# A change to a kernel

A Trainium2 kernel in raw Bass. Each change is traced through the code before it is run; then its result is given, and at the end why.

## The inputs

From the reference program:

~~~python
kernel_name = 'mk_decoder_postln_d4_seqx_r8_3918d8'
~~~

The reference program's inputs, by name, type and shape:

~~~text
x: float32 [8, 128, 256]
ctx_2048: float32 [8, 128, 256]
mask_BxS2_bk0: bool [8, 128]
L0_attn_w_qkv: float32 [3072, 256]
L0_attn_w_proj: float32 [256, 2048]
L0_xattn_Wq: float32 [512, 256]
L0_xattn_Wk: float32 [256, 64]
L0_xattn_Wv: float32 [256, 64]
L0_xattn_Wsk: float32 [256, 64]
L0_xattn_Wsv: float32 [256, 64]
L0_xattn_Wo: float32 [256, 256]
L0_ffn_weight: float32 [256, 256]
L0_ffn_lora_A: float32 [8, 16, 256]
L0_ffn_lora_B: float32 [8, 256, 16]
L0_ffn_router_w: float32 [8, 256]
L1_attn_Wq: float32 [256, 2048]
L1_attn_Wk: float32 [256, 2048]
L1_attn_Wv: float32 [256, 2048]
L1_attn_Wo: float32 [2048, 256]
L1_attn_lambda_init: float32 [16]
L1_xattn_gamma: float32 []
L1_ffn_gate_w: float32 [32, 256]
L1_ffn_Wg: float32 [32, 256, 96]
L1_ffn_Wu: float32 [32, 256, 96]
L1_ffn_Wd: float32 [32, 96, 256]
L1_ffn_cWg: float32 [16, 256, 128]
L1_ffn_cWu: float32 [16, 256, 128]
L1_ffn_cWd: float32 [16, 128, 256]
L2_attn_Wq: float32 [256, 256]
L2_attn_bq: float32 [256]
L2_attn_Wk: float32 [256, 256]
L2_attn_bk: float32 [256]
L2_attn_Wv: float32 [256, 256]
L2_attn_bv: float32 [256]
L2_attn_Wo: float32 [256, 256]
L2_attn_bo: float32 [256]
L2_xattn_w: float32 [256]
L2_xattn_u: float32 [256]
L2_ffn_Wg: float32 [16, 256]
L2_ffn_W1: float32 [16, 176, 256]
L2_ffn_W2: float32 [16, 256, 176]
L2_ffn_W3: float32 [16, 176, 256]
L2_ffn_W1s: float32 [352, 256]
L2_ffn_W2s: float32 [256, 352]
L2_ffn_W3s: float32 [352, 256]
L3_attn_in_proj_w: float32 [256, 1024]
L3_attn_conv_w: float32 [512, 1, 4]
L3_attn_conv_b: float32 [512]
L3_attn_x_proj_w: float32 [512, 160]
L3_attn_dt_proj_w: float32 [128, 512]
L3_attn_dt_proj_b: float32 [512]
L3_attn_out_proj_w: float32 [512, 256]
L3_attn_A_log: float32 [512, 16]
L3_attn_D_param: float32 [512]
L3_ffn_gate_w: float32 [8, 256]
L3_ffn_w1: float32 [8, 128, 256]
L3_ffn_w2: float32 [8, 256, 128]
L3_ffn_w3: float32 [8, 128, 256]
L3_ffn_sw1: float32 [128, 256]
L3_ffn_sw2: float32 [256, 128]
L3_ffn_sw3: float32 [128, 256]
~~~

## The kernel

This version passes the check below. Parts that the changes do not touch are left out, as marked.

~~~python
from collections import namedtuple
from contextlib import ExitStack
import numpy as np
import concourse.bass as bass
from concourse import mybir
F32 = mybir.dt.float32
F32R = mybir.dt.float32r
BF16 = mybir.dt.bfloat16
U16 = mybir.dt.uint16
I32 = mybir.dt.int32
U8 = mybir.dt.uint8
ALU = mybir.AluOpType
# ... lines 13 to 17 left out
SLOTW = 4096
LAYERS = (0, 1, 2, 3, 4, 5, 6, 7, 8, 9, 10, 11)
SM = {}
SMN = 0
for _n, _w in (("r0", 16), ("r1", 64), ("r2", 32), ("r3", 16), ("lam", 16), ("gam", 1), ("bq", 2), ("bqr", 2), ("bk", 2),
               ("bkr", 2), ("bv", 256), ("bo", 256), ("w", 2), ("u", 2), ("cw", 16), ("cb", 4), ("db", 4), ("al", 64),
               ("dp", 4)):
# ... lines 25 to 28 left out
for _n, _w in (("id", 128), ("bm16", 8), ("cos", 128), ("sin", 128), ("lowq", 1), ("lowk", 1)):
# ... lines 30 to 33 left out
for _n, _w in (("idb", 128), ("m0", 512), ("mc", 512)):
    CB[_n] = (CBN, CBN + _w)
    CBN += _w
# ... lines 37 to 43 stand in the diff
RBN = 0
for _n, _w in (("tri", 128), ("ones", 128), ("region", 32)):
# ... lines 46 to 52 stand in the diff
def constants():
    p = np.arange(128)
    cf = np.zeros((128, CFN), np.float32)
# ... lines 56 to 90 left out
            sel[32 * part + np.minimum((128 * i + f) // 176, 16), 56 + i, f] = 1.0
# ... lines 92 to 102 stand in the diff
    return cf, bits(cb), al.reshape(128, 4096), bits(sel.reshape(128, NSEL * 128)), rf, bits(rb)
# ... lines 104 to 109 left out
SEG = ((0, 64), (64, 128), (192, 160), (352, 160))
# ... lines 111 to 123 stand in the diff
    def at(self, n):
        return self.sem, (self.base + n if n > 0 else 0)
class Engine:
    def __init__(self, e, sem):
        self.e, self.sem, self.n, self.seen = e, sem, 0, {}
    def wait_ge(self, sem, value):
        if value > self.seen.get(sem, 0):
            self.seen[sem] = value
            self.e.wait_ge(sem, value)
    def up(self):
        self.n += 1
        return 1
    def settle(self):
        self.wait_ge(self.sem, self.n)
# ... lines 138 to 141 left out
    def tt(self, o, a, b, op):
        return self.e.tensor_tensor(o, a, b, op)
    def ts(self, o, a, s1, op0, s2=None, op1=None):
        if op1 is None:
            return self.e.tensor_scalar(o, a, s1, None, op0)
        return self.e.tensor_scalar(o, a, s1, s2, op0, op1)
    def st3(self, o, a, s, b, op0, op1):
        return self.e.scalar_tensor_tensor(out=o, in0=a, scalar=s, in1=b, op0=op0, op1=op1)
    def red(self, o, i, op, negate=None):
        return self.e.tensor_reduce(o, i, AX, op, negate=negate)
    def scan(self, o, a, b, initial, op0, op1):
        return self.e.tensor_tensor_scan(o, a, b, initial, op0, op1)
def build(nc, A, out):
    with ExitStack() as ctx:
        def sb(name, shape, dt=F32):
# ... lines 157 to 163 stand in the diff
        CT = sb("CT", [128, 2, 1024])
        sm = sb("sm", [128, SMN])
        cf = sb("cf", [128, CFN])
        cb = sb("cb", [128, CBN], BF16)
        CR = sb("CR", [128, NSEL * 128], BF16)
# ... lines 169 to 172 left out
        with nc.sbuf_tensor("WL", [128, 32 * LW], F32) as WL:
            pass
        W = sb("W", [128, 3, SLOTW])
        AR0 = sb("AR0", [128, 11312])
        with nc.sbuf_tensor("AR1", [128, 12288], F32) as AR1:
            pass
        with nc.sbuf_tensor("R1", [128, 12288], F32R) as R1:
            pass
        with nc.sbuf_tensor("R2", [128, 7168], F32R) as R2:
            with nc.sbuf_tensor("AR2", [128, 5120], F32) as AR2:
                pass
        banks = [ctx.enter_context(nc.psum_tensor(f"ps{i}", [128, 512], F32))[:, :] for i in range(8)]
        class Room:
            def __init__(self, *regions):
                self.left = [[t, 0, size] for t, size in regions]
            def take(self, n, dt=F32):
                w = n if dt != BF16 else (n + 1) // 2
                for r in self.left:
                    if r[1] + w <= r[2]:
                        a = r[0][:, r[1]:r[1] + w]
                        r[1] += w
                        return a.bitcast(dt) if dt == BF16 else a
                raise ValueError("no room")
            def ring(self, k, n):
                return [self.take(n) for _ in range(k)]
# ... lines 198 to 214 left out
        s_k = [sem(f"s_k{i}") for i in range(3)]
# ... lines 216 to 224 stand in the diff
        def smc(n):
# ... lines 226 to 234 left out
        def tp(e, o, i):
            n = i.shape[0]
            return e.e.transpose(o, i, ident[0:n, 0:n])
# ... lines 238 to 245 left out
        first_chunk = {}
# ... lines 247 to 250 left out
        released = {}
        def chunk(k):
            return W[:, k % 3, 0:sizes[k]]
        def loaded(k):
            return s_w[k % 3], 16 * (k // 3 + 1)
        Ends = namedtuple("Ends", "added aggr rstd normed xturned xt")
        N = {}
# ... lines 258 to 278 left out
        def dve_add(e, l, b, src, base=None, scalar=None):
# ... lines 280 to 289 left out
        def pool_rstd(e, l, b):
            e.wait_ge(*N[l].aggr.at(b + 1))
            e.ts(rs[:, b:b + 1], mv[:, b, 1:2], 1e-5, ALU.add).then_inc(e.sem, e.up())
            e.settle()
            e.tt(rs[:, b:b + 1], rs[:, b:b + 1], half[:, b:b + 1], ALU.pow).then_inc(N[l].rstd.sem, 1)
# ... lines 295 to 341 left out
        def pe_turn(e, E, T, n=4):
# ... lines 343 to 968 left out
                def copy(j):
                    e.wait_ge(*T.turned.at(j + 1))
                    e.wait_ge(*T.valued.at(j // 2 - 1))
                    e.e.copy(self.P[j % 4], banks[(4, 6)[j % 2]]).then_inc(T.copied.sem, 1)
# ... lines 973 to 1479 left out
            def pe_rank(self, e, b):
                e.wait_ge(*layers[1].T.biased.at(64))
                e.wait_ge(*self.T.weighted.at(b))
                need_xt(e, self.l, b)
                k = banks[2][:, 0:128]
                e.mm(k, XT[:, 0, tok(b)], self.wa[:, 0, :], True, False)
                e.mm(k, XT[:, 1, tok(b)], self.wa[:, 1, :], False, True).then_inc(self.T.ranked.sem, 1)
# ... lines 1487 to 1606 left out
        class ColumnAttention:
# ... lines 1608 to 1650 left out
            def pe(self, e):
                T, l = self.T, self.l
                need_room(e, l)
                for v in range(42):
# ... lines 1655 to 1666 left out
                    if v % 4 == 1 and v >= 13:
                        layers[5].pe_need_bank(e, v // 4 - 3)
# ... lines 1669 to 1678 stand in the diff
            def dve_max(self, e, i):
                T = self.T
                e.wait_ge(*T.scored.at(i // 2 + 1))
                e.wait_ge(*T.exped.at(i - 3))
                e.red(self.m[i % 4][:, 0:2], self.score_bank(i).rearrange("p (h w) -> p h w", h=2), ALU.max,
                      negate=True).then_inc(T.maxed.sem, 1)
            def dve(self, e):
                T, l = self.T, self.l
                need_room(e, l)
                for i in range(2, 83):
# ... lines 1689 to 1691 left out
                    if 0 <= b < 8:
# ... lines 1693 to 1706 stand in the diff
                    s = slice(64 * r, 64 * (r + 1))
                    e.wait_ge(*T.lifted.at(b + 1))
                    e.e.reciprocal(OS[:, s], OS[:, s]).then_inc(e.sem, e.up())
                elif r == 4:
                    e.settle()
                    e.st3(OS[:, 256:512], OS[:, 256:512], smc("gam"), OS[:, 0:256], ALU.mult, ALU.mult).then_inc(T.shared.sem, 1)
# ... lines 1713 to 1750 left out
            def pool_values(self, e, b):
                T = self.T
                e.wait_ge(*T.valued.at(b - 1))
                for h in range(2):
                    to = self.values(b)[:, :, h, :].rearrange("p c (s h d) -> p c s h d", h=2, d=16)[:, :, :, h, :]
# ... lines 1756 to 1769 left out
            def pool(self, e):
                T, l = self.T, self.l
                need_room(e, l)
                e.e.memset(self.VZ[1], 0.0).then_inc(T.zeroed.sem, 1)
                e.wait_ge(*T.zeroed.at(3))
                for b in range(1, 11):
# ... lines 1776 to 1785 stand in the diff
            while f < 128:
                x = (128 * u + f) // width
                n = min(128 - f, width * (x + 1) - 128 * u - f)
                some.append((x, f, n))
                f += n
            return some
        class Experts:
            LAG = 2
            BEGUN = 0
            LATE = 3
            HELD = 4
            FRONTED = 0
            def __init__(self, l, units, free, turn, entries, scaled_in):
# ... lines 1799 to 1818 left out
                first = [sum(n // 768 for n in CHUNKS[l][0:c]) for c in range(len(CHUNKS[l]))]
# ... lines 1820 to 1831 left out
            def weights(self, u):
                c, o = self.where[u]
                return chunk(c)[:, 768 * o:768 * (o + 1)]
# ... lines 1835 to 2074 left out
            def pool(self, e):
                for u in range(3, self.count):
                    self.pool_split(e, u)
                for b in range(4 if self.l < 11 else 8):
                    pool_rstd(e, self.l, b)
        class DispatchedExperts:
            def __init__(self, l):
                self.l = l
# ... lines 2083 to 2122 stand in the diff
            def sp_zero(self, e, regions):
                for x in regions:
# ... lines 2125 to 2136 stand in the diff
                    e.wait_ge(*released[k])
# ... lines 2138 to 2156 stand in the diff
                T = self.T
                e.wait_ge(s_rf, 48 + 32)
                e.wait_ge(*T.chosen.at(b + 1))
                e.mm(self.place(b), self.rbc("tri"), self.mk[:, b], True, False)
                if b == 1:
                    e.mm(self.place(b), self.rbc("ones"), self.mk[:, 0], False, False)
                if b > 1:
# ... lines 2164 to 2177 stand in the diff
                e.wait_ge(*T.xcopied.at(i - 1))
                o = banks[6][:, 256 * (i % 2):256 * (i % 2 + 1)]
                tp(e, o[:, 0:128], self.xg[i % 3][:, 0:128])
                tp(e, o[:, 128:256], self.xg[i % 3][:, 128:256]).then_inc(T.xupright.sem, 1)
# ... lines 2182 to 2199 left out
            def pe_down(self, e, i, at):
                T = self.T
                e.wait_ge(*T.acopied.at(i + 1))
                e.wait_ge(*T.ycopied.at(i))
                o = banks[5][:, 256 * (i % 2):256 * (i % 2 + 1)]
                e.mm(o, self.aL[i % 2][0:96, :], WL[0:96, bass.ds(at[0] + 384, 256)], True, False)
                e.mm(o, self.aS[i % 2], AR1[:, bass.ds(at[1] + 512, 256)], False, True).then_inc(T.down.sem, 1)
            def pe(self, e):
                T = self.T
                self.pe_rank(e, 7)
# ... lines 2210 to 2219 stand in the diff
                    if s + 1 < TILES:
                        at[s + 1] = self.pe_offsets(s + 1)
                    if 1 <= s <= TILES:
                        self.pe_turn_a(e, s - 1)
                    if s + 1 < TILES:
                        self.pe_turn_x(e, s + 1)
                    if s >= 2:
# ... lines 2227 to 2238 stand in the diff
                T = self.T
                if b == 0:
# ... lines 2241 to 2246 stand in the diff
                e.e.max(self.best, self.pad[:, 0:32]).then_inc(e.sem, e.up())
# ... lines 2248 to 2252 left out
                e.ts(self.mk[:, b], self.pad[:, 0:32], BIG, ALU.is_equal).then_inc(T.chosen.sem, 1)
                if b > 0:
                    e.wait_ge(*T.chosen.at(b + 1))
                    e.wait_ge(*T.ranked.at(b))
# ... lines 2257 to 2259 left out
            def dve_slots(self, e, b):
                T = self.T
# ... lines 2262 to 2294 stand in the diff
                T = self.T
                e.wait_ge(*T.kept.at(8))
# ... lines 2297 to 2314 stand in the diff
                    e.wait_ge(*T.lexped.at(1))
                    e.tt(self.ex, self.ex, self.mk, ALU.mult).then_inc(e.sem, e.up())
                    e.settle()
                    e.red(self.s, self.ex, ALU.add).then_inc(e.sem, e.up())
# ... lines 2319 to 2321 left out
                    e.tt(self.ex, self.ex, self.over(self.s, 32), ALU.mult).then_inc(e.sem, e.up())
                    return
# ... lines 2324 to 2330 stand in the diff
                         ALU.mult).then_inc(e.sem, e.up())
# ... lines 2332 to 2338 left out
            def dve_copy_a(self, e, i):
                T = self.T
                o = banks[4][:, 256 * (i % 2):256 * (i % 2 + 1)]
                e.wait_ge(*T.aturned.at(i + 1))
                e.wait_ge(*T.down.at(i - 1))
                e.e.tensor_copy(self.aL[i % 2][0:96, :], o[0:96, 0:128])
                e.e.tensor_copy(self.aS[i % 2], o[:, 128:256]).then_inc(T.acopied.sem, 1)
            def dve_prod(self, e, i):
                T, g, a, u = self.T, self.sg[i % 2], self.a[i % 2], self.gates(i)[:, 1]
                e.wait_ge(*T.silued.at(i + 1))
# ... lines 2349 to 2359 stand in the diff
                    if j < 3:
                        t.then_inc(e.sem, e.up())
                        e.settle()
                t.then_inc(N[l].added.sem, 1)
                e.wait_ge(*N[l].added.at(b + 1))
                e.e.bn_stats(stt[:, b, :], y).then_inc(e.sem, e.up())
# ... lines 2366 to 2381 stand in the diff
                    self.dve_combine(e, b)
# ... lines 2383 to 2385 left out
            def act_copy_x(self, e, i):
                T = self.T
                e.wait_ge(*T.xupright.at(i + 1))
                e.wait_ge(*T.gate.at(i - 1))
                e.e.copy(self.xt[i % 2], banks[6][:, 256 * (i % 2):256 * (i % 2 + 1)]).then_inc(T.xcopied.sem, 1)
            def act_silu(self, e, i):
                T = self.T
                e.wait_ge(*T.gate.at(i + 1))
                e.wait_ge(*T.prod.at(i - 1))
                e.act(self.sg[i % 2], self.gates(i)[:, 0], ACT.Silu).then_inc(T.silued.sem, 1)
# ... lines 2396 to 2404 stand in the diff
                e.e.dma_start(WL[:, 12288:32 * LW], A["gl"][:, 12288:32 * LW]).then_inc(s_late, 16)
                e.wait_ge(*T.lessmax.at(1))
                e.act(self.ex, self.ex, ACT.Exp).then_inc(T.lexped.sem, 1)
# ... lines 2408 to 2416 left out
                    act_copy_state(e, l, b)
# ... lines 2418 to 2447 stand in the diff
            def __init__(self, l):
# ... lines 2449 to 2452 left out
            def rows(u):
# ... lines 2454 to 2476 left out
        class SharedAndTwoExperts(Experts):
# ... lines 2478 to 2484 left out
            def rows(u):
# ... lines 2486 to 2500 left out
            def act_route(self, e, j):
                T = self.T
                if j == 0:
                    e.wait_ge(*T.lessmax.at(1))
                    e.act(self.R.ex, self.R.lg, ACT.Exp, scale=-1.0).then_inc(T.lexped.sem, 1)
            def pool(self, e):
                e.wait_ge(*self.T.shares.at(1))
                self.pool_split(e, 2)
                super().pool(e)
        class RotaryAttention:
# ... lines 2511 to 2518 stand in the diff
                self.v4 = room.take(8 * 16 * 17).rearrange("p (b h e) -> p b h e", b=8, h=16)
                self.KB = room.ring(4, 1024)
                self.E, self.P = room.ring(4, 512), room.ring(3, 512)
                self.m, self.rc = room.ring(4, 4), room.ring(2, 16)
# ... lines 2523 to 2534 stand in the diff
                    for x in range(2):
                        for c2 in range(2):
                            for rot in range(2):
# ... lines 2538 to 2790 left out
            def pool(self, e):
                T, l, five = self.T, self.l, layers[5]
                for n in range(2):
                    for x, dst in ((0, self.q3), (1, self.k3)):
                        for c2 in range(2):
                            t = 8 * n + 4 * x + 2 * c2
# ... lines 2797 to 2804 stand in the diff
# ... lines 2805 to 3624 left out
        layers = [GroupedAttention(0), WindowAttention(1), Lora(2), DifferenceAttention(3), ColumnAttention(4),
                  DispatchedExperts(5), RotaryAttention(6, wkv), wkv, SharedAndFourExperts(8), Mamba(9),
                  MemoryAttention(10), SharedAndTwoExperts(11)]
        at, place = 0, {}
# ... lines 3629 to 3633 left out
        with nc.Block() as block:
            @block.sync
            def _(raw):
                e = Engine(raw, s_own["sp"])
                def weights(k):
                    if k >= 3:
                        e.wait_ge(*released[k - 3])
                    e.e.dma_start(chunk(k), A["wts"][starts[k]:starts[k] + 128 * sizes[k]].rearrange("(p n) -> p n", p=128)).then_inc(s_w[k % 3], 16)
# ... lines 3642 to 3660 left out
                e.e.dma_start(layers[10].m8, A["mask"].partition_broadcast(128)).then_inc(s_m, 16)
                for k in range(6, 9):
# ... lines 3663 to 3673 stand in the diff
                    weights(k)
                layers[8].sp_shares(e, 25)
                for k in range(first_chunk[10], len(sizes)):
# ... lines 3677 to 3683 left out
            def _(raw):
# ... lines 3685 to 3688 left out
            def _(raw):
# ... lines 3690 to 3693 left out
            def _(raw):
# ... lines 3695 to 3698 left out
            def _(raw):
# ... lines 3700 to 3704 left out
def kt(a):
    k, n = a.shape
    return a.reshape(k // 128, 128, n).transpose(1, 0, 2).reshape(128, -1)
def pack(inputs):
    I = {k: np.asarray(v) for k, v in inputs.items()}
    ch = []
# ... lines 3711 to 3714 left out
    if 0 in LAYERS:
        wq, wp = I["L0_attn_w_qkv"], I["L0_attn_w_proj"]
# ... lines 3717 to 3739 left out
    def expert(g, u, d):
        return np.concatenate([g[0:128], u[0:128], g[128:256], u[128:256], pad(d, 256)], 1)
    gl = np.concatenate([expert(I["L1_ffn_Wg"][i], I["L1_ffn_Wu"][i], I["L1_ffn_Wd"][i]) for i in range(32)], 1)
    gs = np.concatenate([expert(I["L1_ffn_cWg"][i], I["L1_ffn_cWu"][i], I["L1_ffn_cWd"][i]) for i in range(16)], 1)
# ... lines 3744 to 3750 stand in the diff
            z[0:2816] = a.reshape(2816, 256)
            z[2816:3168] = s
            return z
# ... lines 3754 to 3768 left out
    def row(a):
# ... lines 3770 to 3782 left out
    small = np.concatenate([np.ascontiguousarray(s[n]) for n in SM], 1)
    cf, cb, al, sel, rf, rb = constants()
# ... lines 3785 to 3788 left out
    xN, xT = both(I["x"])
    if 0 in LAYERS:
# ... lines 3791 to 3798 stand in the diff
    from concourse.bass_utils import run_bass_kernel_spmd as _run
    nc = _bacc.Bacc("TRN2", target_bir_lowering=False, num_devices=1)
    arrays, A = {}, {}
    for name, a in pack(inputs).items():
        arrays[f"in_{name}"] = a
        A[name] = nc.dram_tensor(f"in_{name}", a.shape, mybir.dt.from_np(a.dtype), kind="ExternalInput").ap()
# ... lines 3805 to 3808 left out
~~~

## The check

Each version is built for the chip and then run in the instruction-level simulator with its race detector on. The run must end, and the outputs must be finite and agree with the reference within bounds. A version can fail by a data race, a semaphore race, a deadlock, NaN or inf, wrong values, a read of memory that it has not written, or a refusal by the build. The simulator fills memory that was never written with NaN and refuses most reads of bytes that still belong to an earlier tile.

## Change 1, to the kernel above

~~~diff
--- before.py
+++ after.py
@@ -37,7 +37,7 @@
 NSEL = 24 + 32 + 25
 RF = {}
 RFN = 0
-for _n, _w in (("thr", 8), ("place", 1), ("row", 1), ("large", 32), ("small", 32), ("region", 32)):
+for _n, _w in (("place", 1), ("row", 1), ("own", 1), ("order", 4), ("tag", 8), ("spare", 3), ("large", 32), ("small", 32), ("region", 32)):
     RF[_n] = (RFN, RFN + _w)
     RFN += _w
 RB = {}
@@ -46,7 +46,9 @@
     RB[_n] = (RBN, RBN + _w)
     RBN += _w
 TILES = 63
+LATE = 19
 REGION = 1024
+ROW = 265
 LW, SW = 640, 768
 def bits(a):
     return (np.ascontiguousarray(a, np.float32).view(np.uint32) >> 16).astype(np.uint16)
@@ -92,11 +94,13 @@
     rf = np.zeros((128, RFN), np.float32)
     rb = np.zeros((128, RBN), np.float32)
     ex = np.arange(32)
-    for n, v in (("thr", np.maximum(128.0 * np.arange(8), 0.5) - 1.0 * (np.arange(8) == 0)), ("large", LW * ex),
-                 ("small", SW * (ex // 2)), ("region", REGION * ex)):
+    for n, v in (("order", 128 * TILES + np.arange(4)), ("large", LW * ex), ("small", SW * (ex // 2)),
+                 ("region", REGION * (ex - 32)), ("spare", np.array([0, 0, 32 * REGION]))):
         rf[:, RF[n][0]:RF[n][1]] = v[None, :]
     rf[:, RF["place"][0]] = p
     rf[:, RF["row"][0]] = 128 * p
+    rf[:, RF["own"][0]] = p + 1
+    rf[:, RF["tag"][0]:RF["tag"][1]] = 4 * (128 * np.arange(8)[None, :] + p[:, None])
     rb[:, RB["tri"][0]:RB["tri"][1]] = p[:, None] <= p[None, :]
     rb[:, RB["ones"][0]:RB["ones"][1]] = 1.0
     rb[0, RB["region"][0]:RB["region"][1]] = REGION * ex
@@ -111,13 +115,15 @@
 VPIECES = ((1, 0, 32, 0, 0, 0), (0, 0, 32, 0, 32, 0), (1, 0, 64, 0, 64, 1), (0, 0, 64, 1, 0, 1), (1, 0, 64, 1, 64, 2),
            (1, 64, 32, 2, 0, 2), (0, 32, 32, 2, 32, 2), (0, 64, 32, 2, 64, 2), (1, 32, 32, 2, 96, 3),
            (1, 64, 64, 3, 0, 3), (0, 64, 64, 3, 64, 3))
-CHUNKS = {0: [2560] * 4, 1: [2560], 2: [1040], 3: [4096] * 4, 4: [], 5: [], 6: [3072], 7: [], 8: [3840] * 5,
+CHUNKS = {0: [2560] * 4, 1: [2560], 2: [1040], 3: [4096] * 4, 4: [], 5: [], 6: [], 7: [], 8: [3840] * 5,
           9: [2688, 1536], 10: [], 11: [3840, 3072]}
 ORDER = {8: (4, 0, 1, 2, 3), 11: (1, 0)}
 SHARED = {"read": "kept", "high": "chosen", "rowed": "counted", "scaled": "slots", "lam": "totals", "joined": "tabled",
           "gathered": "places", "oturned": "xupright", "ocopied": "xcopied", "worked": "prod", "gturned": "aturned",
           "gcopied": "acopied", "gwout": "ycopied", "softed": "dproj", "gath_a": "absexp", "gath_d": "onemore",
-          "wproj": "logged", "low": "xproj", "qfirst": "squared"}
+          "wproj": "logged", "low": "xproj", "qfirst": "squared", "vcopied": "fed", "vproj": "duturned",
+          "qplaced": "ducopied", "taken_a": "widened", "taken_d": "startsup", "vplaced": "scanned", "zeroed": "seen",
+          "parity": "spreadC", "shared": "summedup"}
 class Signal:
     def __init__(self, sem, base):
         self.sem, self.base = sem, base
@@ -157,7 +163,8 @@
             return ctx.enter_context(nc.sbuf_tensor(name, shape, dt))
         def sem(name):
             return ctx.enter_context(nc.semaphore(name))
-        X = sb("X", [128, 8, 256])
+        XX = sb("X", [128, 8, ROW])
+        X = XX[:, :, 0:256]
         Y = sb("Y", [128, 8, 256])
         XT = sb("XT", [128, 2, 1024])
         CX = sb("CX", [128, 8, 256])
@@ -216,9 +223,10 @@
         s_b = [sem(f"s_b{i}") for i in range(3)]
         s_sh, s_table = [sem(f"s_sh{i}") for i in range(3)], sem("s_table")
         s_rf, s_zero, s_large, s_late, s_scat = s_c, s_al, s_n, s_y, sem("s_scat")
-        s_xg, s_yg, s_got = s_sh, s_b, [sem(f"s_got{i}") for i in range(4)]
-        xs = nc.dram_tensor("xs", (32 * REGION, 256), F32).ap()
-        ys = nc.dram_tensor("ys", (128 * TILES, 256), F32).ap()
+        s_rot = sem("s_rot")
+        s_xg, s_put, s_z = s_sh, [sem(f"s_put{i}") for i in range(2)], s_b + [sem(f"s_z{i}") for i in range(5)]
+        xs = nc.dram_tensor("xs", (33 * REGION, ROW), F32).ap()
+        zs = nc.dram_tensor("zs", (128 * TILES + 4096, 256), F32).ap()
         sq = nc.dram_tensor("sq", (2, 2, 16, 8, 3, 512), F32).ap()
         shd = nc.dram_tensor("shd", (48, 1024), F32).ap()
         sk = nc.dram_tensor("sk", (2, 2, 8, 8, 3, 512), F32).ap()
@@ -1669,10 +1677,9 @@
                         pe_turn_state(e, l, v // 4 - 3)
                     if v % 4 == 2 and v >= 14:
                         layers[5].pe_logits(e, (v - 14) // 4)
-                    if v % 4 == 2 and v >= 18:
-                        layers[5].pe_rank(e, (v - 18) // 4)
+                    if v % 4 == 0 and v >= 16:
+                        layers[5].pe_rank(e, (v - 16) // 4)
                 layers[5].pe_logits(e, 7)
-                layers[5].pe_rank(e, 6)
             def dve_parity(self, e):
                 e.wait_ge(s_c, 48)
                 e.red(self.par, cfc("bm16").rearrange("p (n h) -> p h n", h=2), ALU.add).then_inc(self.T.parity.sem, 1)
@@ -1693,14 +1700,12 @@
                         self.dve_end(e, b, r)
                     if 0 <= b - 1 < 8 and r == 0:
                         dve_norm(e, l, b - 1)
-                    if r == 4 and b >= 1:
-                        if b >= 2:
-                            layers[5].dve_slots(e, b - 2)
+                    if r == 3 and b >= 1:
                         layers[5].dve_keep(e, b - 1)
-                    if r == 6 and b >= 1:
+                    if r == 5 and b >= 1:
                         layers[5].dve_choose(e, b - 1)
-                layers[5].dve_slots(e, 6)
-                layers[5].dve_keep(e, 7)
+                    if r == 7 and b >= 1:
+                        layers[5].dve_slots(e, b - 1)
             def dve_end(self, e, b, r):
                 T, OS = self.T, self.OS[b % 2]
                 if r < 4:
@@ -1776,10 +1781,10 @@
                     if b < 8:
                         self.pool_keys(e, b)
                         self.pool_values(e, b)
-                    if b >= 5:
-                        layers[5].pool_scatter(e, b - 5)
                     if b >= 3:
                         pool_rstd(e, l, b - 3)
+                    if b >= 4:
+                        layers[5].pool_scatter(e, b - 4)
         shares_sent, tables_sent = [16 * (TILES // 3)] * 3, [0]
         def side_by_side(u, width):
             some, f = [], 0
@@ -2083,40 +2088,40 @@
                 base = 2 * 2304 + 2 * RFN
                 self.rf = CR[:, 2 * 2304:base].bitcast(F32)
                 self.rb = CR[:, base:base + RBN]
-                kept = Room((CR[:, base + RBN:2 * 3584].bitcast(F32), (2 * 3584 - base - RBN) // 2))
                 room = Room((CR[:, base + RBN:2 * 3584].bitcast(F32), (2 * 3584 - base - RBN) // 2),
                             (AR0[:, 10240:11312], 1072))
                 def blocks(n, dt=F32):
                     return room.take(8 * n, dt).rearrange("p (b e) -> p b e", b=8)
-                self.rows2, self.share = blocks(4).bitcast(I32), blocks(4)
-                self.lg, self.mk, self.mS, self.top = blocks(32), blocks(32, BF16), blocks(32), blocks(8)
-                self.rows, self.ex, self.top2 = blocks(4).bitcast(I32), blocks(32), blocks(8)
+                self.share, self.rows = blocks(4), blocks(4).bitcast(I32)
+                self.lg, self.mk, self.mS, self.ex = blocks(32), blocks(32, BF16), blocks(32), blocks(32)
                 self.macc = [room.take(32, BF16) for _ in range(2)]
                 self.pad, self.cut, self.best = room.take(40), room.take(8), room.take(8)
                 self.m, self.s = room.take(8), room.take(8)
-                self.t, self.cum, self.first, self.hit, self.back = (room.take(32) for _ in range(5))
-                self.prod, self.offsets = room.take(96), room.take(3)
-                self.tab = room.take(4).bitcast(I32)
-                self.cmp = self.ex.rearrange("p b e -> p (b e)").rearrange("p (e k) -> p e k", e=32)
-                self.mS2 = self.lg
-                self.equal = CR[:, 512:4608].bitcast(F32)[:, 0:1024].rearrange("p (b j e) -> p b j e", b=8, j=4)
+                self.n, self.t, self.back, self.edge = room.take(32).bitcast(I32), room.take(32), room.take(32), room.take(33)
+                self.below, self.hit, self.start = (room.take(w) for w in (33, 32, 32))
+                self.prod, self.offsets, self.tab = room.take(96), room.take(3), room.take(3).bitcast(I32)
+                self.wide, self.own = room.take(128), room.take(TILES)
+                self.same, self.dest = room.ring(3, 4), [a.bitcast(I32) for a in room.ring(3, 1)]
+                self.to = room.take(1)
+                self.equal = XT[:, 0, :].rearrange("p (b j e) -> p b j e", b=8, j=4)
                 tiles = Room((AR0[:, 8192:10240], 2048))
                 self.sg, self.a, self.aL, self.aS = tiles.ring(2, 224), tiles.ring(2, 224), tiles.ring(2, 128), tiles.ring(2, 128)
                 rings = Room((Y[:, :, :].rearrange("p b n -> p (b n)"), 2048))
-                self.xg, self.xt, self.yg = rings.ring(3, 256), rings.ring(2, 256), rings.ring(3, 256)
-                self.G = [CR[:, 512 + 2048 * i:2560 + 2048 * i].bitcast(F32).rearrange("p (j n) -> p j n", j=4) for i in range(2)]
-                self.G += [AR1[:, 10240 + 1024 * i:11264 + 1024 * i].rearrange("p (j n) -> p j n", j=4) for i in range(2)]
+                self.xg, self.xt, self.yg = rings.ring(3, ROW), rings.ring(2, 256), rings.ring(2, 256)
+                self.G = [W[:, 2 * (b // 4), 1024 * (b % 4):1024 * (b % 4 + 1)] for b in range(8)]
                 n = TILES
                 self.T = stage(logits=8, kept=8, chosen=8, counted=8, ranked=8, slots=8, totals=1, tabled=1, lessmax=1, lexped=1,
-                               places=1, shares=1, xupright=n, xcopied=n, gate=n, silued=n, prod=n, aturned=n, acopied=n,
-                               down=n, ycopied=n)
+                               shares=1, widened=1, startsup=1, owned=1, xupright=n, xcopied=n, gate=n, silued=n, prod=n,
+                               aturned=n, acopied=n, down=n, ycopied=n, directed=n, collected=8)
                 self.router = smc("r1")
             def rfc(self, n):
                 return self.rf[:, RF[n][0]:RF[n][1]]
             def rbc(self, n):
                 return self.rb[:, RB[n][0]:RB[n][1]]
             def place(self, b):
-                return banks[7][:, 256 + 32 * b:288 + 32 * b]
+                return banks[7][:, 256 + 32 * b:288 + 32 * b] if b < 5 else banks[b - 4][:, 0:32]
+            def ids(self, b):
+                return XX[:, b, 256:260]
             def sp_constants(self, e):
                 e.e.dma_start(self.rf, A["rf"]).then_inc(s_rf, 16)
                 e.e.dma_start(self.rb.bitcast(U16), A["rb"]).then_inc(s_rf, 16)
@@ -2125,12 +2130,12 @@
                     e.e.dma_start(xs[REGION * x:REGION * (x + 1), :], A["zero"]).then_inc(s_zero, 16)
             def sp_load(self, e, i):
                 e.wait_ge(*self.T.xupright.at(i - 2))
-                r = nc.values_load(self.tab[i:i + 1, 2:3], engines=[mybir.EngineType.SP], min_val=0, max_val=31 * REGION + 896,
-                                   skip_runtime_bounds_check_because="a tile starts in its expert's region")
-                e.e.dma_start(self.xg[i % 3], xs[bass.ds(r, 128), :]).then_inc(s_xg[i % 3], 16)
-            def sp_store(self, e, i):
-                e.wait_ge(*self.T.ycopied.at(i + 1))
-                e.e.dma_start(ys[128 * i:128 * (i + 1), :], self.yg[i % 3]).then_inc(s_yg[i % 3], 16)
+                e.wait_ge(*self.T.directed.at(i - 2))
+                at = nc.values_load(self.tab[i:i + 1, 2:3], engines=[mybir.EngineType.SP], min_val=0, max_val=32 * REGION,
+                                    skip_runtime_bounds_check_because="a tile's rows lie in its expert's region")
+                if i == 0:
+                    e.wait_ge(s_scat, 16 * 32)
+                e.e.dma_start(self.xg[i % 3], xs[bass.ds(at, 128), :]).then_inc(s_xg[i % 3], 16)
             def sp(self, e):
                 T = self.T
                 for k, o in ((9, 0), (7, 4096), (8, 8192)):
@@ -2138,19 +2143,20 @@
                     e.e.dma_start(WL[:, o:o + 4096], A["gl"][:, o:o + 4096]).then_inc(s_large, 16)
                 e.wait_ge(*N[3].added.at(8))
                 e.e.dma_start(AR1[:, :], A["gs"]).then_inc(s_large, 16)
-                e.wait_ge(s_scat, 16 * 32)
                 e.wait_ge(*T.tabled.at(1))
-                for i in range(3):
+                for i in range(TILES):
                     self.sp_load(e, i)
-                for s in range(-1, TILES + 2):
-                    if s + 4 < TILES:
-                        self.sp_load(e, s + 4)
-                    if s >= 2:
-                        self.sp_store(e, s - 2)
-                e.wait_ge(*T.down.at(TILES))
+                    if i == 8:
+                        layers[6].sp_weights(e)
+                for i in range(2):
+                    e.wait_ge(s_put[i], 16 * ((TILES + 1 - i) // 2))
+                for b in range(8):
+                    e.e.dma_start(self.G[b], zs[128 * TILES + 512 * b:128 * TILES + 512 * (b + 1), :].rearrange("(p j) n -> p (j n)", j=4)).then_inc(s_z[b], 16)
             def pe_logits(self, e, b):
                 e.wait_ge(s_c, 48)
                 need_xt(e, self.l, b)
+                if b >= 5:
+                    e.wait_ge(*layers[4].T.exped.at(64))
                 e.mm(self.place(b), XT[:, 0, tok(b)], self.router[:, 0:32], True, False)
                 e.mm(self.place(b), XT[:, 1, tok(b)], self.router[:, 32:64], False, True).then_inc(self.T.logits.sem, 1)
             def pe_rank(self, e, b):
@@ -2164,14 +2170,21 @@
                     e.wait_ge(*T.counted.at(b - 1))
                     e.mm(self.place(b), self.rbc("ones"), self.macc[b % 2], False, False)
                 e.mm(self.place(b), self.rbc("ones"), self.rbc("region"), False, True).then_inc(T.ranked.sem, 1)
+            def pe_need_bank(self, e, b):
+                e.wait_ge(*self.T.slots.at(min(b, 5)))
             def pe_totals(self, e):
                 T = self.T
                 e.wait_ge(*T.counted.at(7))
                 e.mm(banks[0][:, 0:32], self.rbc("ones"), self.macc[0], True, True).then_inc(T.totals.sem, 1)
+            def pe_starts(self, e):
+                e.wait_ge(*self.T.widened.at(1))
+                tp(e, banks[1][:, 0:TILES], self.wide[0:TILES, :]).then_inc(self.T.startsup.sem, 1)
             def pe_offsets(self, i):
                 why = "offsets are made of an expert's number"
-                return [nc.values_load(self.tab[i:i + 1, x:x + 1], engines=[mybir.EngineType.PE], min_val=0, max_val=most,
-                                       skip_runtime_bounds_check_because=why) for x, most in ((0, 31 * LW), (1, 15 * SW))]
+                _, at = nc.values_load_multi_w_load_instructions(
+                    self.tab[i:i + 1, 0:2], engines=[mybir.EngineType.PE], min_val=0, max_val=31 * LW,
+                    skip_runtime_bounds_check_because=why)
+                return at[0], nc.s_assert_within(at[1], 0, 15 * SW, skip_runtime_bounds_check_because=why)
             def pe_turn_x(self, e, i):
                 T = self.T
                 e.wait_ge(s_xg[i % 3], 16 * (i // 3 + 1))
@@ -2210,10 +2223,11 @@
                 self.pe_totals(e)
                 e.wait_ge(s_large, 16 + 64)
                 e.wait_ge(*T.tabled.at(1))
+                self.pe_starts(e)
                 at = {0: self.pe_offsets(0)}
                 self.pe_turn_x(e, 0)
                 for s in range(TILES + 2):
-                    if s == 19:
+                    if s == LATE:
                         e.wait_ge(s_late, 32 + 16)
                     if s < TILES:
                         self.pe_gate(e, s, at[s])
@@ -2227,12 +2241,8 @@
                         self.pe_down(e, s - 2, at.pop(s - 2))
                 for b in range(4):
                     pe_turn_state(e, self.l, b)
-            def pe_need_bank(self, e, b):
-                e.wait_ge(*self.T.kept.at(b))
-                e.wait_ge(*self.T.slots.at(b - 1))
             def dve_keep(self, e, b):
                 T = self.T
-                e.wait_ge(*T.ranked.at(b))
                 e.wait_ge(*T.logits.at(b + 1))
                 e.e.tensor_copy(self.lg[:, b], self.place(b)).then_inc(T.kept.sem, 1)
             def dve_choose(self, e, b):
@@ -2241,6 +2251,7 @@
                     e.wait_ge(s_rf, 48 + 32)
                     e.e.memset(self.pad[:, 32:40], -BIG).then_inc(e.sem, e.up())
                     e.e.memset(self.cut, -BIG).then_inc(e.sem, e.up())
+                    e.e.tensor_copy(XX[:, :, 264:265], self.rfc("tag").unsqueeze(2)).then_inc(e.sem, e.up())
                 e.wait_ge(*T.kept.at(b + 1))
                 e.ts(self.pad[:, 0:32], self.lg[:, b], CLAMP, ALU.min).then_inc(e.sem, e.up())
                 e.settle()
@@ -2262,33 +2273,38 @@
                 e.wait_ge(*T.ranked.at(b + 1))
                 e.tt(self.mS[:, b], self.place(b), self.mk[:, b], ALU.mult).then_inc(e.sem, e.up())
                 e.settle()
-                e.e.max(self.top[:, b], self.mS[:, b]).then_inc(e.sem, e.up())
-                e.settle()
-                e.ts(self.rows[:, b], self.top[:, b, 0:4], -1.0, ALU.add).then_inc(T.slots.sem, 1)
+                e.e.max(XX[:, b, 256:264], self.mS[:, b]).then_inc(e.sem, e.up())
+                e.settle()
+                e.ts(self.rows[:, b], self.ids(b), -1.0, ALU.add).then_inc(T.slots.sem, 1)
             def dve_table(self, e):
                 T = self.T
+                e.e.memset(self.edge[:, 0:1], 0.0).then_inc(e.sem, e.up())
                 e.wait_ge(*T.totals.at(1))
-                e.tt(self.cmp, banks[0][:, 0:32].unsqueeze(2).broadcast_to([128, 32, 8]),
-                     self.rfc("thr").unsqueeze(1).broadcast_to([128, 32, 8]), ALU.is_gt).then_inc(e.sem, e.up())
-                e.settle()
-                e.red(self.t, self.cmp, ALU.add).then_inc(e.sem, e.up())
-                e.settle()
-                e.scan(self.cum, self.t, self.t, 0.0, ALU.add, ALU.max).then_inc(e.sem, e.up())
-                e.settle()
-                e.tt(self.first, self.cum, self.t, ALU.subtract).then_inc(e.sem, e.up())
-                e.settle()
-                e.ts(self.hit, self.first, self.rfc("place"), ALU.is_le).then_inc(e.sem, e.up())
-                e.st3(self.back, self.first, -128.0, self.rfc("region"), ALU.mult, ALU.add).then_inc(e.sem, e.up())
-                e.settle()
-                e.st3(self.hit, self.cum, self.rfc("place"), self.hit, ALU.is_gt, ALU.mult).then_inc(e.sem, e.up())
-                e.settle()
-                e.tt(self.prod[:, 0:32], self.hit, self.rfc("large"), ALU.mult).then_inc(e.sem, e.up())
-                e.tt(self.prod[:, 32:64], self.hit, self.rfc("small"), ALU.mult).then_inc(e.sem, e.up())
-                e.st3(self.prod[:, 64:96], self.back, self.rfc("row"), self.hit, ALU.add, ALU.mult).then_inc(e.sem, e.up())
-                e.settle()
-                e.red(self.offsets, self.prod.rearrange("p (x e) -> p x e", x=3), ALU.add).then_inc(e.sem, e.up())
-                e.settle()
-                e.e.tensor_copy(self.tab[:, 0:3], self.offsets).then_inc(T.tabled.sem, 1)
+                e.ts(self.n, banks[0][:, 0:32], 127.0, ALU.add).then_inc(e.sem, e.up())
+                e.settle()
+                e.ts(self.n, self.n, 7, ALU.logical_shift_right).then_inc(e.sem, e.up())
+                e.settle()
+                e.ts(self.t, self.n, 1.0, ALU.max).then_inc(e.sem, e.up())
+                e.settle()
+                e.scan(self.edge[:, 1:33], self.t, self.t, 0.0, ALU.add, ALU.max).then_inc(e.sem, e.up())
+                e.settle()
+                e.ts(self.below, self.edge, self.rfc("place"), ALU.is_le).then_inc(e.sem, e.up())
+                e.st3(self.back, self.edge[:, 0:32], -128.0, self.rfc("region"), ALU.mult, ALU.add).then_inc(e.sem, e.up())
+                e.settle()
+                e.tt(self.hit, self.below[:, 0:32], self.below[:, 1:33], ALU.subtract).then_inc(e.sem, e.up())
+                e.settle()
+                p = self.prod.rearrange("p (x e) -> p x e", x=3)
+                e.tt(p[:, 0], self.hit, self.rfc("large"), ALU.mult).then_inc(e.sem, e.up())
+                e.tt(p[:, 1], self.hit, self.rfc("small"), ALU.mult).then_inc(e.sem, e.up())
+                e.st3(p[:, 2], self.back, self.rfc("row"), self.hit, ALU.add, ALU.mult).then_inc(e.sem, e.up())
+                e.settle()
+                e.red(self.offsets, p, ALU.add).then_inc(e.sem, e.up())
+                e.settle()
+                e.tt(self.tab, self.offsets, self.rfc("spare"), ALU.add).then_inc(T.tabled.sem, 1)
+                e.ts(self.wide, self.offsets[:, 2:3].broadcast_to([128, 128]), 32.0 * REGION, ALU.add).then_inc(T.widened.sem, 1)
+            def dve_own(self, e):
+                e.wait_ge(*self.T.startsup.at(1))
+                e.ts(self.own, banks[1][:, 0:TILES], self.rfc("own"), ALU.add).then_inc(self.T.owned.sem, 1)
             def over(self, v, n):
                 return v.unsqueeze(2).broadcast_to([128, 8, n])
             def dve_less(self, e):
@@ -2297,18 +2313,6 @@
                 e.red(self.m, self.lg, ALU.max).then_inc(e.sem, e.up())
                 e.settle()
                 e.tt(self.ex, self.lg, self.over(self.m, 32), ALU.subtract).then_inc(T.lessmax.sem, 1)
-            def dve_places(self, e):
-                T = self.T
-                e.wait_ge(*T.lessmax.at(1))
-                e.tt(self.mS2, self.mS, self.back.unsqueeze(1).broadcast_to([128, 8, 32]), ALU.subtract).then_inc(e.sem, e.up())
-                e.settle()
-                e.tt(self.mS2, self.mS2, self.mk, ALU.mult).then_inc(e.sem, e.up())
-                e.settle()
-                for b in range(8):
-                    t = e.e.max(self.top2[:, b], self.mS2[:, b])
-                t.then_inc(e.sem, e.up())
-                e.settle()
-                e.ts(self.rows2, self.top2[:, :, 0:4], -1.0, ALU.add).then_inc(T.places.sem, 1)
             def dve_shares(self, e, part):
                 T = self.T
                 if part == 0:
@@ -2324,7 +2328,7 @@
                 h = slice(4 * (part - 1) % 8, 4 * (part - 1) % 8 + 4)
                 if part < 3:
                     e.tt(self.equal[:, h], self.mS[:, h].unsqueeze(2).broadcast_to([128, 4, 4, 32]),
-                         self.top[:, h, 0:4].unsqueeze(3).broadcast_to([128, 4, 4, 32]), ALU.is_equal).then_inc(e.sem, e.up())
+                         XX[:, h, 256:260].unsqueeze(3).broadcast_to([128, 4, 4, 32]), ALU.is_equal).then_inc(e.sem, e.up())
                 elif part < 5:
                     e.settle()
                     e.tt(self.equal[:, h], self.equal[:, h], self.ex[:, h].unsqueeze(2).broadcast_to([128, 4, 4, 32]),
@@ -2349,11 +2353,26 @@
                 e.wait_ge(*T.aturned.at(i - 1))
                 e.tt(a[:, 0:96], g[:, 0:96], u[:, 0:96], ALU.mult)
                 e.st3(a[:, 96:224], g[:, 96:224], 0.05, u[:, 96:224], ALU.mult, ALU.mult).then_inc(T.prod.sem, 1)
+            def dve_same(self, e, i):
+                e.wait_ge(*self.T.owned.at(1))
+                e.wait_ge(s_xg[i % 3], 16 * (i // 3 + 1))
+                e.ts(self.same[i % 3], self.xg[i % 3][:, 256:260], self.own[:, i:i + 1], ALU.is_equal).then_inc(e.sem, e.up())
+            def dve_direct(self, e, i):
+                e.settle()
+                e.st3(self.same[i % 3], self.rfc("order"), self.xg[i % 3][:, 264:265], self.same[i % 3], ALU.add,
+                      ALU.mult).then_inc(e.sem, e.up())
+            def dve_dest(self, e, i):
+                T = self.T
+                e.settle()
+                if i >= 3:
+                    e.wait_ge(s_put[(i - 3) % 2], 16 * ((i - 3) // 2 + 1))
+                e.red(self.to, self.same[i % 3], ALU.max).then_inc(e.sem, e.up())
+                e.settle()
+                e.ts(self.dest[i % 3], self.rfc("place"), 128.0 * i, ALU.add, self.to, ALU.max).then_inc(T.directed.sem, 1)
             def dve_combine(self, e, b):
-                T, l, y, G = self.T, self.l, Y[:, b, :], self.G[b % 4]
-                e.wait_ge(*T.places.at(1))
+                T, l, y, G = self.T, self.l, Y[:, b, :], self.G[b].rearrange("p (j n) -> p j n", j=4)
                 e.wait_ge(*T.shares.at(1))
-                e.wait_ge(s_got[b % 4], 64 * (b // 4 + 1))
+                e.wait_ge(s_z[b], (96 if b < 3 else 0) + 16)
                 need_x(e, l, b)
                 for j in range(4):
                     t = e.st3(y, G[:, j, :], self.share[:, b, j:j + 1], y if j else X[:, b, :], ALU.mult, ALU.add)
@@ -2366,16 +2385,21 @@
                 e.settle()
                 e.e.bn_aggr(mv[:, b, :], stt[:, b, :]).then_inc(N[l].aggr.sem, 1)
             def dve(self, e):
+                self.dve_keep(e, 7)
                 self.dve_choose(e, 7)
                 self.dve_slots(e, 7)
                 self.dve_table(e)
                 self.dve_less(e)
-                self.dve_places(e)
+                self.dve_own(e)
                 for s in range(TILES + 1):
+                    if s < TILES:
+                        self.dve_same(e, s)
                     if s >= 1:
                         self.dve_copy_a(e, s - 1)
                     if s < TILES:
+                        self.dve_direct(e, s)
                         self.dve_prod(e, s)
+                        self.dve_dest(e, s)
                     if 4 <= s < 11:
                         self.dve_shares(e, s - 4)
                 for b in range(4):
@@ -2396,9 +2420,9 @@
             def act_copy_y(self, e, i):
                 T = self.T
                 e.wait_ge(*T.down.at(i + 1))
-                if i >= 3:
-                    e.wait_ge(s_yg[i % 3], 96 + 16 * (i // 3))
-                e.e.copy(self.yg[i % 3], banks[5][:, 256 * (i % 2):256 * (i % 2 + 1)]).then_inc(T.ycopied.sem, 1)
+                if i >= 2:
+                    e.wait_ge(s_put[i % 2], 16 * (i // 2))
+                e.e.copy(self.yg[i % 2], banks[5][:, 256 * (i % 2):256 * (i % 2 + 1)]).then_inc(T.ycopied.sem, 1)
             def act(self, e):
                 T, l = self.T, self.l
                 e.wait_ge(*N[l - 1].added.at(8))
@@ -2418,30 +2442,24 @@
             def pool_scatter(self, e, b):
                 T = self.T
                 if b == 0:
-                    e.wait_ge(s_zero, 16 + 16 * 32)
+                    e.wait_ge(s_zero, 16 + 16 * 33)
                 need_x(e, self.l, b)
                 e.wait_ge(*T.slots.at(b + 1))
                 for j in range(4):
                     e.e.indirect_dma_start(xs[:, :], bass.IndirectOffsetOnAxis(ap=self.rows[:, b, j:j + 1], axis=0),
-                                           X[:, b, :], None).then_inc(s_scat, 16)
-            def pool_gather(self, e, b):
-                T = self.T
-                if b == 0:
-                    e.wait_ge(*T.places.at(1))
-                    for i in range(3):
-                        e.wait_ge(s_yg[i], 96 + 16 * (TILES // 3))
-                    e.wait_ge(*T.shares.at(1))
-                e.wait_ge(*N[self.l].added.at(b - 3))
-                for j in range(4):
-                    e.e.indirect_dma_start(self.G[b % 4][:, j, :], None, ys[:, :],
-                                           bass.IndirectOffsetOnAxis(ap=self.rows2[:, b, j:j + 1], axis=0)).then_inc(s_got[b % 4], 16)
+                                           XX[:, b, :], None).then_inc(s_scat, 16)
+            def pool_put(self, e, i):
+                T = self.T
+                e.wait_ge(*T.directed.at(i + 1))
+                e.wait_ge(*T.ycopied.at(i + 1))
+                e.e.indirect_dma_start(zs[:, :], bass.IndirectOffsetOnAxis(ap=self.dest[i % 3], axis=0), self.yg[i % 2],
+                                       None).then_inc(s_put[i % 2], 16)
             def pool(self, e):
-                self.pool_scatter(e, 6)
                 self.pool_scatter(e, 7)
-                for b in range(6):
-                    self.pool_gather(e, b)
-                    if 1 <= b < 5:
-                        pool_rstd(e, self.l, b - 1)
+                for i in range(TILES):
+                    self.pool_put(e, i)
+                for b in range(4):
+                    pool_rstd(e, self.l, b)
         class SharedAndFourExperts(Experts):
             BEGUN = 1
             FRONTED = 1
@@ -2511,8 +2529,9 @@
             def __init__(self, l, after):
                 self.l, self.after = l, after
                 room, early = after.room, after.early
-                w = chunk(first_chunk[l])
-                self.ws = [w[:, 512 * i:512 * (i + 1)].rearrange("p (c n) -> p c n", c=2) for i in range(6)]
+                self.wq = [CR[:, 512 + 1024 * i:1536 + 1024 * i].bitcast(F32) for i in range(4)]
+                self.wq += [CR[:, 7168 + 1024 * i:8192 + 1024 * i].bitcast(F32) for i in range(2)]
+                self.ws = [w.rearrange("p (c n) -> p c n", c=2) for w in self.wq]
                 self.tmp = early.ring(4, 512)
                 self.q3 = early.take(2048).rearrange("p (c n) -> p c n", c=2)
                 self.k3 = room.take(2048).rearrange("p (c n) -> p c n", c=2)
@@ -2523,12 +2542,15 @@
                 self.ox, self.oT = room.ring(2, 256), room.ring(2, 256)
                 self.T = stage(ones=1, made=24, taken=24, roped=8, keyed=16, scored=32, maxed=32, exped=32, turned=32,
                                copied=32, valued=32, divided=8, upright=8, lifted=8, biased=8, wout=8)
-                released[first_chunk[l]] = self.T.wout.at(8)
+            def sp_weights(self, e):
+                e.wait_ge(*N[self.l - 2].added.at(8))
+                for i, w in enumerate(self.wq):
+                    e.e.dma_start(w, A["wrot"][:, 512 * i:512 * (i + 1)]).then_inc(s_rot, 16)
             def made(self, n, x, c2, rot):
                 return 12 * n + 4 * x + 2 * c2 + rot
             def pe(self, e):
                 T, l = self.T, self.l
-                e.wait_ge(*loaded(first_chunk[l]))
+                e.wait_ge(s_rot, 16 * 6)
                 for n in range(2):
                     for b in range(4 * n, 4 * n + 4):
                         need_xt(e, l, b)
@@ -2797,8 +2819,6 @@
                             if t in (0, 2):
                                 for b in (4 + t, 5 + t):
                                     pool_rstd(e, 5, b)
-                                    if t == 0:
-                                        five.pool_gather(e, b + 2)
                             if t == 4:
                                 e.wait_ge(*five.T.down.at(TILES))
                                 e.e.memset(self.v4[:, :, :, 16:17], 1.0).then_inc(T.ones.sem, 1)
@@ -3663,11 +3683,12 @@
                     weights(k)
                 layers[5].sp_zero(e, range(16))
                 weights(9)
-                layers[5].sp_zero(e, range(16, 32))
+                layers[5].sp_zero(e, range(16, 33))
                 layers[5].sp(e)
-                for k in range(10, 13):
+                weights(10)
+                e.wait_ge(*N[5].added.at(8))
+                for k in range(11, 13):
                     weights(k)
-                e.wait_ge(*N[5].added.at(8))
                 e.e.dma_start(CR[:, 5120:7168].bitcast(U16), A["sel"][:, 5120:7168]).then_inc(s_sel, 16)
                 for k in range(13, first_chunk[10]):
                     released_by_shares(k - 3)
@@ -3744,7 +3765,7 @@
     rot = np.arange(256).reshape(16, 2, 8)[:, ::-1].reshape(256)
     if 6 in LAYERS:
         q, k, v, o = (I["L2_attn_W" + n] for n in "qkvo")
-        ch.append(np.concatenate([kt(q.T), kt(q[rot].T), kt(k.T), kt(k[rot].T), kt(v.T), kt(o.T)], 1))
+        wrot = np.concatenate([kt(q.T), kt(q[rot].T), kt(k.T), kt(k[rot].T), kt(v.T), kt(o.T)], 1)
     if 8 in LAYERS:
         def up(a, s):
             z = np.zeros((3200, 256), np.float32)
@@ -3791,8 +3812,8 @@
         xT = np.ascontiguousarray(xT.reshape(128, 2, 8, 8, 4, 4).transpose(0, 1, 3, 4, 2, 5)).reshape(128, 2, 1024)
     cN, cT = both(I["ctx_2048"])
     return {"wts": wts, "small": small, "cf": cf, "cb": cb, "alibi": al.reshape(128, 8, 512), "sel": sel, "xN": xN,
-            "xT": xT, "cN": cN, "cT": cT, "rf": rf, "rb": rb, "gl": gl, "gs": gs,
-            "zero": np.zeros((REGION, 256), np.float32),
+            "xT": xT, "cN": cN, "cT": cT, "rf": rf, "rb": rb, "gl": gl, "gs": gs, "wrot": wrot,
+            "zero": np.zeros((REGION, ROW), np.float32),
             "mask": np.ascontiguousarray(I["mask_BxS2_bk0"]).reshape(1024)}
 def kernel(**inputs):
     import concourse.bacc as _bacc
~~~

### Trace

1. The diff, in order.
- The RF table loses `thr` and gains `own`, `order`, `tag`, `spare`. `ROW = 265`.
- Chunk 10 moves from layer 6 to layer 8, and SHARED gains pairs.
- X becomes a view of `XX [128, 8, 265]`. New semaphores include `s_rot`, `s_put` and the last five of `s_z`. DRAM `xs` gets 33 regions and `zs` replaces `ys`.
- Layer 4's PE and DVE call layer 5's rank, keep, choose and slots at other steps, and the scatter moves up one.
- Layer 5 has new rooms, `equal` in XT, G in W slots 0 and 2, and places 5 to 7 in banks 1 to 3.
- The SP, PE, DVE, ACT and Pool programs of layer 5 change. `pe_starts` and `dve_own` use bank 1.
- Layer 6's weights go to CR. SP's chunk order, packing and zero array follow.

2. RF table and ids. RFN = 1+1+1+4+8+3+96 = 114. `rf` takes CR 4608:4836, `rb` 4836:5124, and the room runs to 7168. The rank matmuls give REGION·e + rank, counted from 1. `rows` is that minus 1. `own` is the tile start + p + 1, equal to the id of the row at start + p. The ids agree.

3. Table. `edge[0]` = 0 and the scan fills 1:33. `hit` = below[e] − below[e+1] is 1 exactly for edge[e] ≤ p < edge[e+1]. The start is REGION(e−32) − 128·edge + 128p + 32·REGION. A spare tile gets 32·REGION, the zeroed 33rd region, whose ids 0 match nothing. The tile count is at most floor((4096 + 32·127)/128) = 63 = TILES, closed.

4. Destinations. A live row goes to 8064 + j + 4·token, at most 8064 + 4095, inside the 12160 rows of `zs`. A dead row goes to 128i + p. All are distinct within one scatter. The tag column is written in `dve_choose(0)` and later settles precede the first `slots` increment, on which the scatter waits.

5. Rings. `sp_load(i)` overwrites xg[i%3] after `xupright.at(i-2)` and `directed.at(i-2)`, so PE and DVE have left tile i−3. For i = 5 that is tile 2. `act_copy_y(i)` waits `16 * (i // 2)` on s_put[i%2]: for i = 4 the value is 32, puts 0 and 2. `dve_dest(5)` waits s_put[0] ≥ 32, put 2, before dest[2]. For i = 62 it waits s_put[1] ≥ 16·30, put 59. No count can be met early: the next put on its semaphore follows an `act_copy_y` that waited for the same count, closed. The final waits are 16·32 and 16·31, matching 63 puts.

6. Does the DVE wait inside `dve_dest(i)` close a cycle? Put i−3 needs down(i−3), issued at PE step i−1, which needs acopied(i−3) from DVE step i−2. Load i needs directed of i−3. No cycle.

7. Layer 4 schedule. PE at v = 17 calls need_bank(1), now `slots.at(1)`, and rank(0) was issued at v = 16. The offset of b and r lies in left-out lines; `dve_norm(b-1)` at r = 0 of round b is what the turn of state 1 at v = 17 needs, that is round 2, later than slots(0) at r = 7 of round 1. So the new wait asks nothing later than a wait already there. Logits 5 to 7 wait `exped.at(64)`, so scores in banks 1 to 3 are spent.

8. `equal` in XT. Readers of the old XT are the logits matmuls. `dve_shares` follows `kept` 8 on DVE, and kept follows logits. The layer 5 state copies come after `added`, which follows the shares. Closed.

9. G in W. Slots 0 and 2 held chunks 9 and 8, and SP waits `released[k]` for both before it loads `WL` over them; the G loads stand behind the final waits on `s_put`, so behind the last put and with it PE's last `down`. Chunks 11 and 12 now load after `N[5].added.at(8)`; chunk 10 uses slot 1. Closed.

10. Layer 6 weights in CR 512:4608 and 7168:9216. `sel` index 56+i begins at 56·128 = 7168 and has 25 matrices. The printed SP lines reload only 5120:7168. Whether 7168:9216 is reloaded elsewhere before layer 8's 25 units lies in left-out lines. The same question already exists for 512:4608, which the earlier G overwrote. Suspicious, not decided.

11. Bank 1. `pe_starts` writes `banks[1][:, 0:TILES]` and increments startsup. `dve_own` waits startsup and reads `banks[1][:, 0:TILES]`, then increments owned. Who waits on owned? Only `dve_same`, on DVE itself. Is the read ordered before PE's next write of bank 1?
- After `pe_starts` PE runs `pe_offsets(0)`, `pe_turn_x(0)`, `pe_gate(0)`, then `pe_turn_x(1)`, down not yet, then `pe_gate(1)`.
- turn_x needs `s_xg`; loads 0 to 2 have `directed.at` of at most 0, so no DVE step after tabled.
- The ACT copies of xt need xupright and a gate count. ACT's `lessmax` wait is met before `dve_own` in DVE order.
- The first PE wait on DVE's tile loop in printed lines is `pe_turn_a(0)`, on prod, issued in step 1 after gate(1).
- The name owned is new, so the unchanged `pe_gate` cannot wait on it.

12. Which bank does gate(1) take? `gates(i)` is left out, but banks 4, 5 and 6 serve aturned, down and xupright. Each gate pair is 2·224 columns, one bank. The gates therefore sit among banks 0 to 3 and 7, and a ring from bank 0 puts gate(1) in bank 1. An unseen ring-reuse wait on prod would name no tile for i = 1. The Trainium skill's PSUM page says a TensorE write and a VectorE read of one bank and quadrant at once are a collision, whatever the columns. The old totals read in bank 0 was ordered by `tabled`; this new read has no such wait behind it.

13. Weighing. Indices, rings and DRAM traffic hold. The first open place is `dve_own`'s read of bank 1 against an early gate matmul: no printed wait orders them, and only the unseen bank choice could save it. The CR overwrite at 7168 would come later, as wrong values or NaN. The forecast is a data race on PSUM, with real doubt left by the hidden gate lines.

Verdict before the run: it fails with a data race (chance of passing: 42 in 100).

### Result

The version passed the check. It also gave the right result on a Trainium2 chip.

## Why change 1 passed

A near version failed with a data race:

~~~text
RaceCondition: Single-core race (core 0)
WRITE(zs) without proper synchronization with prior op WRITE(zs) that updates s_put0 to 16, but this WRITE only waited on s_put0 >= 0. Both are SDMA packets (numbered per (queue, engine) ring, over the whole run, in the order their producers registered them): prior is packets on SWDGE queue 0 (qPoolDynamic) engines 13,14,15 (#44 on engine 0); current is packets on SWDGE queue 0 (qPoolDynamic) engines 9,10,11,12,13,14,15 (#45 on engine 0): the two DMAs spray these bytes over their engines differently (or the simulator does not know which engine moves which byte of one of them, as for a DMA tran [cut]
[cut]
~~~

From that version to this one:

~~~diff
--- before.py
+++ after.py
@@ -38,5 +38,5 @@
 RF = {}
 RFN = 0
-for _n, _w in (("place", 1), ("row", 1), ("own", 1), ("order", 4), ("tag", 8), ("large", 32), ("small", 32), ("region", 32)):
+for _n, _w in (("place", 1), ("row", 1), ("own", 1), ("order", 4), ("tag", 8), ("spare", 3), ("large", 32), ("small", 32), ("region", 32)):
     RF[_n] = (RFN, RFN + _w)
     RFN += _w
@@ -95,5 +95,6 @@
     rb = np.zeros((128, RBN), np.float32)
     ex = np.arange(32)
-    for n, v in (("order", 1 + np.arange(4)), ("large", LW * ex), ("small", SW * (ex // 2)), ("region", REGION * ex)):
+    for n, v in (("order", 128 * TILES + np.arange(4)), ("large", LW * ex), ("small", SW * (ex // 2)),
+                 ("region", REGION * (ex - 32)), ("spare", np.array([0, 0, 32 * REGION]))):
         rf[:, RF[n][0]:RF[n][1]] = v[None, :]
     rf[:, RF["place"][0]] = p
@@ -225,6 +226,6 @@
         s_rot = sem("s_rot")
         s_xg, s_put, s_z = s_sh, [sem(f"s_put{i}") for i in range(2)], s_b + [sem(f"s_z{i}") for i in range(5)]
-        xs = nc.dram_tensor("xs", (32 * REGION, ROW), F32).ap()
-        zs = nc.dram_tensor("zs", (4097, 256), F32).ap()
+        xs = nc.dram_tensor("xs", (33 * REGION, ROW), F32).ap()
+        zs = nc.dram_tensor("zs", (128 * TILES + 4096, 256), F32).ap()
         sq = nc.dram_tensor("sq", (2, 2, 16, 8, 3, 512), F32).ap()
         shd = nc.dram_tensor("shd", (48, 1024), F32).ap()
@@ -2131,5 +2132,5 @@
                 e.wait_ge(*self.T.xupright.at(i - 2))
                 e.wait_ge(*self.T.directed.at(i - 2))
-                at = nc.values_load(self.tab[i:i + 1, 2:3], engines=[mybir.EngineType.SP], min_val=0, max_val=32 * REGION - 128,
+                at = nc.values_load(self.tab[i:i + 1, 2:3], engines=[mybir.EngineType.SP], min_val=0, max_val=32 * REGION,
                                     skip_runtime_bounds_check_because="a tile's rows lie in its expert's region")
                 if i == 0:
@@ -2151,5 +2152,5 @@
                     e.wait_ge(s_put[i], 16 * ((TILES + 1 - i) // 2))
                 for b in range(8):
-                    e.e.dma_start(self.G[b], zs[1 + 512 * b:513 + 512 * b, :].rearrange("(p j) n -> p (j n)", j=4)).then_inc(s_z[b], 16)
+                    e.e.dma_start(self.G[b], zs[128 * TILES + 512 * b:128 * TILES + 512 * (b + 1), :].rearrange("(p j) n -> p (j n)", j=4)).then_inc(s_z[b], 16)
             def pe_logits(self, e, b):
                 e.wait_ge(s_c, 48)
@@ -2300,6 +2301,6 @@
                 e.red(self.offsets, p, ALU.add).then_inc(e.sem, e.up())
                 e.settle()
-                e.e.tensor_copy(self.tab, self.offsets).then_inc(T.tabled.sem, 1)
-                e.e.tensor_copy(self.wide, self.offsets[:, 2:3].broadcast_to([128, 128])).then_inc(T.widened.sem, 1)
+                e.tt(self.tab, self.offsets, self.rfc("spare"), ALU.add).then_inc(T.tabled.sem, 1)
+                e.ts(self.wide, self.offsets[:, 2:3].broadcast_to([128, 128]), 32.0 * REGION, ALU.add).then_inc(T.widened.sem, 1)
             def dve_own(self, e):
                 e.wait_ge(*self.T.startsup.at(1))
@@ -2368,9 +2369,9 @@
                 e.red(self.to, self.same[i % 3], ALU.max).then_inc(e.sem, e.up())
                 e.settle()
-                e.e.tensor_copy(self.dest[i % 3], self.to).then_inc(T.directed.sem, 1)
+                e.ts(self.dest[i % 3], self.rfc("place"), 128.0 * i, ALU.add, self.to, ALU.max).then_inc(T.directed.sem, 1)
             def dve_combine(self, e, b):
                 T, l, y, G = self.T, self.l, Y[:, b, :], self.G[b].rearrange("p (j n) -> p j n", j=4)
                 e.wait_ge(*T.shares.at(1))
-                e.wait_ge(s_z[b], 16)
+                e.wait_ge(s_z[b], (96 if b < 3 else 0) + 16)
                 need_x(e, l, b)
                 for j in range(4):
@@ -2442,5 +2443,5 @@
                 T = self.T
                 if b == 0:
-                    e.wait_ge(s_zero, 16 + 16 * 32)
+                    e.wait_ge(s_zero, 16 + 16 * 33)
                 need_x(e, self.l, b)
                 e.wait_ge(*T.slots.at(b + 1))
@@ -3683,5 +3684,5 @@
                 layers[5].sp_zero(e, range(16))
                 weights(9)
-                layers[5].sp_zero(e, range(16, 32))
+                layers[5].sp_zero(e, range(16, 33))
                 layers[5].sp(e)
                 weights(10)
~~~

The riskiest place is `pool_put`: 63 scatters into `zs`, up to two in flight, since put 1 has no `s_put` wait on put 0. No two may name the same row. `e.ts(self.dest[i % 3], self.rfc("place"), 128.0 * i, ALU.add, self.to, ALU.max)` sends a dead row to 128i + p, at most 8063. `order` starts live rows at `128 * TILES` = 8064 and ends them at 8064 + 4·1023 + 3 = 12159, the last of the 12160 rows. All are distinct.

In the near version `dest` was a copy of `self.to`, which is 0 for every dead row, and `zs` had 4097 rows with row 0 as the dump. Its message has one WRITE(zs) unordered with the put that raised `s_put0` to 16. That prior write is on engines 13 to 15, the later one on 9 to 15. The later one is put 1, since put 2 and every later put come after a wait on `s_put0`. Live rows of the two tiles have distinct destinations, so the bytes they share are row 0, where both send their dead rows.

A second duplicate is also gone. Without `spare`, an unused tile had start 0 and `own` = p + 1, so it matched expert 0's ids and repeated its destinations. It now reads `32 * REGION`, the 33rd zeroed region, whose ids 0 never match. The rule, that two DMAs' writes to the same bytes, as in these two puts, need a wait between them, comes from the message and the DMA skill page.

The trace in hindsight. Step 12 went wrong. It says "a ring from bank 0 puts gate(1) in bank 1", though no printed line gives that bank or the waits of `pe_gate`. Step 13 made this guess the forecast, although the printed lines show only that no wait on `owned` exists outside DVE. The verdict should have rested on what they settle: `startsup` orders the transpose before the read in `dve_own`. The run reports no conflict there; which bank or wait keeps it apart cannot be said.

Step 4 found the destinations distinct only "within one scatter"; it did not say that they are distinct across the puts in flight, which is the real risk, although its own formulas show it. Step 3 closed the spare tile, and step 13 rightly let the indices and DRAM traffic stand.

Step 3's bound of 63 tiles leaves out `e.ts(self.t, self.n, 1.0, ALU.max)`, which gives an empty expert one tile. With z empty experts the bound is z + floor((4096 + 127(32 − z))/128), still 63 for z up to 28, so the finding stands. Step 10's suspicion about 7168:9216 was left open and is not a fault the passing run shows.

To carry over. When a change scatters padded tiles to DRAM with several DMAs in flight, compute the destination of every dead row and every unused tile, and check that no two puts share a row. Do not turn an unprinted bank assignment into a forecast of a collision.
